# A change to a kernel

A Trainium2 kernel in raw Bass. Each change is traced through the code before it is run; then its result is given, and at the end why.

## The inputs

From the reference program:

~~~python
kernel_name = 'mk_decoder_preln_d2_seqx_r8_58d4a9'
~~~

The reference program's inputs, by name, type and shape:

~~~text
x: float32 [4, 512, 128]
ctx_1024: float32 [4, 32, 128]
fside_BxSxS2_0: float32 [4, 512, 32]
mask_Bx1xS2_ik0: int32 [4, 1, 32]
mask_BxSxS2_ik1: int32 [4, 512, 32]
L0_attn_w_qkv: float32 [128, 384]
L0_attn_wo: float32 [128, 128]
L0_attn_lambda_q1: float32 [8]
L0_attn_lambda_q2: float32 [8]
L0_attn_lambda_k1: float32 [8]
L0_attn_lambda_k2: float32 [8]
L0_attn_norm_w: float32 [16, 8]
L0_ffn_gate_w: float32 [8, 128]
L0_ffn_gate_up_proj: float32 [8, 128, 256]
L0_ffn_down_proj: float32 [8, 128, 128]
L1_attn_Wq: float32 [128, 1024]
L1_attn_Wk: float32 [128, 256]
L1_attn_Wv: float32 [128, 256]
L1_attn_Wo: float32 [1024, 128]
L1_xattn_wq_k: float32 [128, 128]
L1_xattn_wq_b: float32 [128]
L1_xattn_wk_k: float32 [128, 128]
L1_xattn_wk_b: float32 [128]
L1_xattn_wv_k: float32 [128, 128]
L1_xattn_wv_b: float32 [128]
L1_xattn_wo_k: float32 [128, 128]
L1_xattn_wo_b: float32 [128]
L1_ffn_wg_red: float32 [16, 128]
L1_ffn_wg: float32 [8, 16]
L1_ffn_w1: float32 [8, 128, 512]
L1_ffn_b1: float32 [8, 512]
L1_ffn_w2: float32 [8, 512, 128]
L1_ffn_b2: float32 [8, 128]
~~~

## The kernel

This version passes the check below. Parts that the changes do not touch are left out, as marked.

~~~python
from contextlib import ExitStack
import concourse.bass as bass
from concourse import mybir
F32 = mybir.dt.float32
BF16 = mybir.dt.bfloat16
I32 = mybir.dt.int32
ALU = mybir.AluOpType
ACT = mybir.ActivationFunctionType
AX_X = mybir.AxisListType.X
P = 128
B, S, D = 4, 512, 128
SB = S // P
NT = B * SB
KEYS = 32
# ... lines 15 to 22 left out
def wait(eng, sem, value):
    if isinstance(value, int) and value <= 0:
        return
    eng.wait_ge(sem, value)
def spread(ap, axis, n):
    ap = ap.unsqueeze(axis)
    shape = list(ap.shape)
    shape[axis] = n
    return ap.broadcast_to(shape)
class Scope:
# ... lines 33 to 39 left out
    def sb(self, name, shape, dt=F32):
        return self.ctx.enter_context(self.nc.sbuf_tensor(f"{self.prefix}_{name}", shape, dt))
    def ps(self, name, shape, dt=F32):
        return self.ctx.enter_context(self.nc.psum_tensor(f"{self.prefix}_{name}", shape, dt))
    def sem(self, name):
        self.sems.append(self.nc.alloc_semaphore(f"{self.prefix}_{name}"))
        return self.sems[-1]
    def block(self):
        return self.ctx.enter_context(self.nc.Block())
class Chain:
    def __init__(self, eng, sem):
        self.eng, self.sem, self.n = eng, sem, 0
    def __call__(self, ins):
        self.n += 1
        ins.then_inc(self.sem, 1)
        self.eng.wait_ge(self.sem, self.n)
class LayerNorm:
    EPS = 1e-5
    def __init__(self, sc, g, psum):
# ... lines 59 to 63 left out
        self.stat, self.aggr, self.eps = sc.sem("ln_stat"), sc.sem("ln_aggr"), sc.sem("ln_eps")
        self.rstd_s, self.norm = sc.sem("ln_rstd"), sc.sem("ln_norm")
        self.turned, self.xt = sc.sem("ln_turned"), sc.sem("ln_xt")
# ... lines 67 to 75 left out
    def gpsimd(self, pool):
        for b in range(B):
            t = slice(SB * b, SB * b + SB)
            pool.wait_ge(self.aggr, SB * (b + 1))
            pool.tensor_scalar(self.ve[:, t], self.mv[:, t, 1], self.EPS, None, ALU.add).then_inc(self.eps, 1)
            pool.wait_ge(self.eps, b + 1)
            pool.tensor_tensor(self.rstd[:, t], self.ve[:, t], self.g.mhalf[:, 0:SB], ALU.pow).then_inc(self.rstd_s, 1)
    def vector_norm(self, dve):
        for b in range(B):
            dve.wait_ge(self.rstd_s, b + 1)
            for n in range(SB * b, SB * b + SB):
                dve.tensor_scalar(self.g.XN[:, n, :], self.g.X[:, n, :], self.mv[:, n, 0:1],
                                  self.rstd[:, n:n + 1], ALU.subtract, ALU.mult).then_inc(self.norm, 1)
    def tensor(self, pe):
        for b in range(B):
# ... lines 91 to 95 left out
            last.then_inc(self.turned, 1)
    def scalar(self, act):
        for b in range(B):
            act.wait_ge(self.turned, b + 1)
            act.activation(self.g.XT[:, b * S:(b + 1) * S], self.psum[b % 2][:, :], ACT.Copy).then_inc(self.xt, 1)
    def ready(self, eng, b):
        eng.wait_ge(self.xt, b + 1)
# ... lines 103 to 105 left out
HD0 = D // H0
HALF = HD0 // 2
QUADS = 8
UNITS = B * QUADS
W0 = 32
SHIFT = 24
Q_SLOTS = {"hi": [(0, 3, 1)], "mid": [(3, 2, 1)], "lo": [(5, 1, 1)]}
K_SLOTS = {"hi": [(0, 2, 3), (5, 1, 1)], "mid": [(1, 2, 3)], "lo": [(2, 1, 1)]}
def stage_project0(nc, g, dram, out):
    with ExitStack() as ctx:
        sc = Scope(nc, ctx, "p0")
        bank = [sc.ps(f"bank{i}", [P, 512]) for i in range(2)]
        ln = LayerNorm(sc, g, [sc.ps(f"ln{i}", [P, 512]) for i in range(2)])
# ... lines 119 to 123 left out
        x_in = [sc.sem(f"x_in{b}") for b in range(B)]
        w_in, const, tok0, tok1, qkv, s_hi, s_v, s_rest, s_mid, s_lo = (
            sc.sem(n) for n in ("w_in", "const", "q_padded", "k_padded", "qkv", "hi_done", "v_done", "rest_done", "mid_done",
                                "lo_done"))
        placed = {n: sc.sem("placed_" + n) for n in ("pool", "act", "act_hi", "dve")}
        block = sc.block()
        def placements(n, which, part):
            buf = {"hi": hi, "mid": mid, "lo": lo}[part]
            tok, slots, col = {"q": (g.q_tok, Q_SLOTS, 0), "k": (g.k_tok, K_SLOTS, D)}[which]
            units = slice(QUADS * (n // SB), QUADS * (n // SB) + QUADS)
            dst = tok[:, units, n % SB, :].rearrange("p g (j s d) -> p g j s d", s=W0 // HALF, d=HALF)
            src = buf[:, n % 2, col:col + D].rearrange("p (g j d) -> p g j d", g=QUADS, d=HALF)
            return [(dst[:, :, :, s0:s0 + step * (count - 1) + 1:step, :], spread(src, 3, count))
# ... lines 137 to 150 left out
        def _(pool):
            pool.memset(g.mhalf[:, :], -0.5).then_inc(const, 1)
            pool.memset(g.ident[:, :], 0.0).then_inc(const, 1)
            pool.wait_ge(const, 2)
            pool.affine_select(out=g.ident[:, :], in_=g.ident[:, :], compare_op=ALU.not_equal, fill=1.0, base=0,
                               pattern=[[-1, P]], channel_multiplier=1).then_inc(const, 1)
            pool.wait_ge(const, 3)
            pool.tensor_copy(g.ident16[:, :], g.ident[:, :]).then_inc(const, 1)
            pool.iota(g.rank[:, :], pattern=[[-1, E]], base=E, channel_multiplier=0,
                      allow_small_or_imprecise_dtypes=True).then_inc(const, 1)
            ln.gpsimd(pool)
            v = g.q_tok[:, :, :, :].rearrange("p i t (j w) -> p (i t j) w", w=W0)
            pool.memset(v[:, :, SHIFT:W0], 0.0).then_inc(tok0, 1)
# ... lines 164 to 169 left out
        def _(dve):
            v = g.k_tok[:, :, :, :].rearrange("p i t (j w) -> p (i t j) w", w=W0)
            dve.memset(v[:, :, SHIFT:SHIFT + 3], 1.0).then_inc(tok1, 1)
            dve.memset(v[:, :, SHIFT + 3:W0], 0.0).then_inc(tok1, 1)
            ln.vector_stats(dve, lambda e, b: e.wait_ge(x_in[b], 16))
            ln.vector_norm(dve)
            for n in range(NT):
# ... lines 177 to 180 left out
                dve.tensor_tensor(rest[:, k, :], bank[k][:, 0:2 * D], hi[:, k, :], ALU.subtract).then_inc(s_rest, 1)
# ... lines 182 to 184 left out
                dve.tensor_tensor(lo[:, k, :], rest[:, k, :], mid[:, k, :], ALU.subtract).then_inc(s_lo, 1)
# ... lines 186 to 202 left out
                          start=True, stop=True).then_inc(qkv, 1)
        @block.scalar
        def _(act):
            def place_mid(n):
                act.wait_ge(s_mid, n + 1)
                for dst, src in single_placements(n, "q", "mid"):
                    last = act.activation(dst, src, ACT.Copy)
                last.then_inc(placed["act"], 1)
            ln.scalar(act)
            for n in range(NT):
                k = n % 2
                act.wait_ge(qkv, n + 1)
                act.activation(g.v_tok[:, QUADS * (n // SB):QUADS * (n // SB) + QUADS, n % SB, :],
                               bank[k][:, 2 * D:3 * D].rearrange("p (g w) -> p g w", g=QUADS), ACT.Copy).then_inc(s_v, 1)
                wait(act, placed["pool"], n - 1)
                wait(act, s_rest, n - 1)
                wait(act, placed["act_hi"], n - 1)
                act.activation(hi[:, k, :], bank[k][:, 0:2 * D], ACT.Copy).then_inc(s_hi, 1)
                if n:
                    place_mid(n - 1)
                act.wait_ge(s_hi, n + 1)
                for dst, src in single_placements(n, "k", "hi"):
                    last = act.activation(dst, src, ACT.Copy)
                last.then_inc(placed["act_hi"], 1)
            place_mid(NT - 1)
def stage_attention0(nc, g):
# ... lines 229 to 242 stand in the diff
        left = sc.sb("left", [P, SB, 4])
        o_sb = sc.sb("o_sb", [P, S])
        o_tok = [sc.sb(f"o_tok{i}", [P, SB * 4, HD0 + 1]) for i in range(2)]
        rsum = [sc.sb(f"rsum{i}", [P, SB * 4]) for i in range(2)]
        o_n = sc.sb("o_n", [P, SB * 4, HD0])
        lamv = sc.sb("lamv", [P, 4, HD0])
# ... lines 249 to 364 stand in the diff
            dve.reduce_sum(lams[:, 0:2], lamp[:, :, :], AX_X).then_inc(lam, 1)
            dve.wait_ge(lam, 3)
# ... lines 367 to 440 stand in the diff
            pool.wait_ge(lam, 5)
            def body(i, par, at):
# ... lines 443 to 457 stand in the diff
                    dst = g.a_unit[:, n, :, :, :].rearrange("p t h d -> p (t h) d")
                    pool.tensor_tensor(dst, o[:, :, 0, :], o[:, :, 1, :], ALU.add).then_inc(comb, 1)
            run(pool, body)
def stage_output0(nc, g):
    with ExitStack() as ctx:
        sc = Scope(nc, ctx, "o0")
        bank = [sc.ps(f"bank{i}", [P, SB, P]) for i in range(2)]
        sq = sc.sb("sq", [P, 2, S])
        ms = sc.sb("ms", [P, B, 64])
        rms = sc.sb("rms", [P, B, 64])
        rinv = sc.sb("rinv", [P, B, 64])
        nw = sc.sb("nw", [P, H0, HD0])
        nwt = sc.sb("nwt", [P, HD0, H0])
        normed = sc.sb("normed", [P, B, S])
        nw_in, s_sq, s_ss, s_ms, s_rt, s_ri, s_n1, s_n2, s_nw, s_mm, s_res, out_s = (sc.sem(n) for n in (
            "nw_in", "sq", "sumsq", "meansq", "root", "recip", "scaled", "normed", "nw", "projected", "residual",
            "out"))
        block = sc.block()
        @block.sync
        def _(sp):
            sp.dma_start(nw[:, :, :], g.dram["L0_attn_norm_w"].partition_broadcast(P)).then_inc(nw_in, 16)
        @block.gpsimd
        def _(pool):
            for b in range(B):
                wait(pool, s_ss, b - 1)
                a = g.a_unit[:, QUADS * b:QUADS * b + QUADS, :, :, :].rearrange("p g t h d -> p (g t h d)")
                pool.tensor_tensor(sq[:, b % 2, :], a, a, ALU.mult).then_inc(s_sq, 1)
        @block.vector
        def _(dve):
# ... lines 487 to 489 left out
            for b in range(B):
                dve.wait_ge(s_sq, b + 1)
                dve.reduce_sum(ms[:, b, :], sq[:, b % 2, :].rearrange("p (r d) -> p r d", d=HD0), AX_X).then_inc(s_ss, 1)
                dve.wait_ge(s_ss, b + 1)
                dve.tensor_scalar(ms[:, b, :], ms[:, b, :], 1.0 / HD0, 1e-6, ALU.mult, ALU.add).then_inc(s_ms, 1)
            dve.wait_ge(s_nw, 1)
            for b in range(B):
                dve.wait_ge(s_rt, b + 1)
                dve.reciprocal(rinv[:, b, :], rms[:, b, :]).then_inc(s_ri, 1)
                dve.wait_ge(s_ri, b + 1)
                a = g.a_unit[:, QUADS * b:QUADS * b + QUADS, :, :, :].rearrange("p g t h d -> p (g t h) d")
                dve.tensor_tensor(a, a, spread(rinv[:, b, :], 2, HD0), ALU.mult).then_inc(s_n1, 1)
                dve.wait_ge(s_n1, b + 1)
                v = normed[:, b, :].rearrange("p (d g h t) -> p d g h t", d=HD0, g=QUADS, h=2)
                for d in range(HD0):
                    last = dve.tensor_tensor(
                        v[:, d, :, :, :].rearrange("p g h t -> p g t h"),
                        g.a_unit[:, QUADS * b:QUADS * b + QUADS, :, :, d],
                        spread(nwt[:, d, :].rearrange("p (g h) -> p g h", h=2), 2, SB), ALU.mult)
                last.then_inc(s_n2, 1)
            for b in range(B):
                dve.wait_ge(s_mm, b + 1)
                x = g.X[:, SB * b:SB * b + SB, :]
                dve.tensor_tensor(x, x, bank[b % 2][:, :, :], ALU.add).then_inc(s_res, 1)
# ... lines 514 to 528 left out
def stage_cross0(nc, g):
    with ExitStack() as ctx:
        sc = Scope(nc, ctx, "c0")
        ln = LayerNorm(sc, g, [sc.ps(f"ln{i}", [P, 512]) for i in range(2)])
        logits = [sc.ps(f"logits{i}", [P, SB, KEYS]) for i in range(2)]
        wt_ps = [sc.ps(f"wt{i}", [P, P]) for i in range(2)]
        o_ps = [sc.ps(f"o{i}", [P, SB, D]) for i in range(2)]
        diag = sc.sb("diag", [P, B, SB, D])
        rows = sc.sb("rows", [KEYS, B, D])
# ... lines 538 to 540 left out
        nmax = sc.sb("nmax", [P, B, SB])
        rsum = sc.sb("rsum", [P, B, SB])
        wt = sc.sb("wt", [P, B, P])
        zero, ctx_in, mask_in, s_bias, s_ct, s_ctx, s_lg, s_l1, s_nm, s_z, s_e, s_sum, s_r, s_w, s_wt, s_o, s_x = (
            sc.sem(n) for n in ("zero", "ctx_in", "mask_in", "bias", "ctx_turned", "ctx_t", "logits", "biased",
                                "max", "shifted", "exp", "sum", "recip", "w_turned", "w_copied", "out", "residual"))
        block = sc.block()
        @block.sync
        def _(sp):
            sp.dma_start(rows[:, :, :], g.dram["ctx_1024"].rearrange("b k d -> k b d")).then_inc(ctx_in, 16)
            sp.dma_start(mask[:, :, :], g.dram["mask_Bx1xS2_ik0"].rearrange("b o k -> (o b) k").partition_broadcast(P)
                         ).then_inc(mask_in, 16)
            sp.wait_ge(zero, 1)
# ... lines 554 to 557 left out
        def _(pool):
            pool.memset(diag[:, :, :, :], 0.0).then_inc(zero, 1)
# ... lines 560 to 563 left out
        def _(dve):
# ... lines 565 to 567 left out
            for b in range(B):
                dve.wait_ge(s_lg, b + 1)
                dve.scalar_tensor_tensor(out=w[:, b], in0=logits[b % 2][:, :, :], scalar=float(D) ** -0.5,
                                         in1=spread(bias[:, b, :], 1, SB), op0=ALU.mult, op1=ALU.add).then_inc(s_l1, 1)
                dve.wait_ge(s_l1, b + 1)
                dve.tensor_reduce(nmax[:, b, :], w[:, b], AX_X, ALU.max, negate=True).then_inc(s_nm, 1)
                dve.wait_ge(s_nm, b + 1)
                dve.tensor_tensor(w[:, b], w[:, b], spread(nmax[:, b, :], 2, KEYS), ALU.add).then_inc(s_z, 1)
            for b in range(B):
                dve.wait_ge(s_e, b + 1)
                dve.reduce_sum(rsum[:, b, :], w[:, b], AX_X).then_inc(s_sum, 1)
            dve.wait_ge(s_sum, B)
            dve.reciprocal(rsum[:, :, :], rsum[:, :, :]).then_inc(s_r, 1)
            dve.wait_ge(s_r, 1)
            for b in range(B):
                dve.wait_ge(s_o, b + 1)
                for t in range(SB):
                    x = g.X[:, SB * b + t, :]
                    last = dve.scalar_tensor_tensor(out=x, in0=o_ps[b % 2][:, t, :], scalar=rsum[:, b, t:t + 1],
# ... lines 587 to 589 left out
        def _(pe):
# ... lines 591 to 604 left out
            for b in range(B):
# ... lines 606 to 608 left out
                pe.transpose(wt_ps[b % 2][:, :], w[:, b].rearrange("p t k -> p (t k)"), g.ident[:, :]).then_inc(s_w, 1)
# ... lines 610 to 614 left out
        def _(act):
            act.wait_ge(s_ct, 1)
            act.activation(g.ctx_t[:, :], wt_ps[0][:, :], ACT.Copy).then_inc(s_ctx, 1)
            ln.scalar(act)
            for b in range(B):
                act.wait_ge(s_z, b + 1)
                act.activation(w[:, b], w[:, b], ACT.Exp).then_inc(s_e, 1)
            for b in range(B):
                act.wait_ge(s_w, b + 1)
                act.activation(wt[:, b, :], wt_ps[b % 2][:, :], ACT.Copy).then_inc(s_wt, 1)
E = 8
class Router:
    def __init__(self, sc, g):
# ... lines 628 to 634 left out
        self.logit_s, self.shifted, self.exp, self.chain, self.done = (
            sc.sem(n) for n in ("rt_logits", "rt_shifted", "rt_exp", "rt_chain", "rt_done"))
    def scalar(self, act):
        act.wait_ge(self.shifted, 1)
        act.activation(self.p[:, :, :], self.p[:, :, :], ACT.Exp).then_inc(self.exp, 1)
    def softmax(self, dve, link, logits):
        dve.wait_ge(self.logit_s, 1)
        link(dve.tensor_reduce(self.v[:, :], logits, AX_X, ALU.max, negate=True))
        dve.tensor_tensor(self.p[:, :, :], logits, spread(self.v[:, :], 2, E), ALU.add).then_inc(self.shifted, 1)
        dve.wait_ge(self.exp, 1)
# ... lines 645 to 653 left out
    def top2(self, dve, logits, eps):
# ... lines 655 to 663 left out
        for last in (False, True):
# ... lines 665 to 669 left out
        dve.tensor_tensor(self.route[:, :, :].rearrange("p e n -> p n e"), self.p[:, :, :],
                          spread(self.v[:, :], 2, E), ALU.mult).then_inc(self.done, 1)
    def top1(self, dve, logits):
# ... lines 673 to 675 left out
        dve.tensor_tensor(self.route[:, :, :].rearrange("p e n -> p n e"), self.pick[0][:, :, :],
                          spread(self.score[:, :], 2, E), ALU.mult).then_inc(self.done, 1)
def stage_mixture0(nc, g):
    with ExitStack() as ctx:
        sc = Scope(nc, ctx, "m0")
# ... lines 681 to 692 left out
        w_in = [sc.sem(f"w_in{i}") for i in range(2)]
        gw_in, gw_t, gw_s, s_gu, s_silu, s_h, s_dn, s_x = (
            sc.sem(n) for n in ("gw_in", "gw_turned", "gw_copied", "gate_up", "silu", "hidden", "down",
# ... lines 696 to 698 left out
        def run(eng, body):
            body(0, True)
            with eng.Fori(1, E // 2) as r:
                body(r, False)
# ... lines 703 to 705 left out
            def body(r, first):
                for u in range(2):
                    e = 2 * r + u
                    if not first:
                        sp.wait_ge(s_dn, 4 * (e - 1))
                    sp.dma_start(wgu[u][:, :], g.dram["L0_ffn_gate_up_proj"][e]).then_inc(w_in[u], 16)
                    sp.dma_start(wdn[u][:, :], g.dram["L0_ffn_down_proj"][e]).then_inc(w_in[u], 16)
# ... lines 713 to 735 left out
            def body(r, first):
                for u in range(2 * B):
                    t = 2 * B * r + u
                    if u % B == 0:
                        pe.wait_ge(w_in[u // B], 32 * (r + 1))
                    wait(pe, s_silu, t - 1)
                    wait(pe, s_h, t - 1)
                    k, b = u % 2, u % B
                    for half, dst in ((0, gate[k]), (1, up[k])):
                        last = pe.matmul(dst[:, :], wgu[u // B][:, half * D:(half + 1) * D],
                                         g.XT[:, b * S:(b + 1) * S], start=True, stop=True)
                    last.then_inc(s_gu, 1)
                    if not (first and u == 0):
                        down_of(t - 1, (u - 1) % (2 * B))
# ... lines 750 to 757 left out
            def body(r, first):
                for u in range(2 * B):
                    t = 2 * B * r + u
                    act.wait_ge(s_gu, t + 1)
                    wait(act, s_h, t - 1)
                    act.activation(silu[u % 2][:, :], gate[u % 2][:, :], ACT.Silu).then_inc(s_silu, 1)
            run(act, body)
        @block.vector
        def _(dve):
# ... lines 767 to 770 left out
            def add(t, e, u):
# ... lines 772 to 778 left out
            def body(r, first):
                for u in range(2 * B):
                    t = 2 * B * r + u
                    dve.wait_ge(s_silu, t + 1)
                    wait(dve, s_dn, t - 1)
                    dve.tensor_tensor(hid[u % 2][:, :], silu[u % 2][:, :], up[u % 2][:, :],
                                      ALU.mult).then_inc(s_h, 1)
                    if not (first and u == 0):
                        add(t - 1, 2 * r + (u - 1) // B, (u - 1) % (2 * B))
# ... lines 788 to 792 left out
def stage_attention1(nc, g):
    with ExitStack() as ctx:
        sc = Scope(nc, ctx, "a1")
        score = [sc.ps(f"score{i}", [P, S]) for i in range(SB)]
        turn = [sc.ps(f"turn{i}", [P, S]) for i in range(2)]
        acc = sc.ps("acc", [P, S])
# ... lines 799 to 811 left out
        nmax = sc.sb("nmax", [P, 2, SB])
        rsum = sc.sb("rsum", [P, 2, SB])
# ... lines 814 to 822 left out
        N = UNITS1
        def run(eng, body):
            body(0, 0, 0)
            with eng.Fori(0, (N - 2) // 2) as r:
                for u in range(2):
                    body(2 * r + (1 + u), (1 + u) % 2, 1)
            body(N - 1, (N - 1) % 2, N - 1)
            body(N, N % 2, N)
        def has_unit(at): return at < N
        def has_next(at): return at + 1 < N
# ... lines 833 to 850 left out
            def body(i, par, at):
                if at + 2 < N:
                    sp.wait_ge(pj, 3 * (i + 1))
                    load(i + 2, par)
# ... lines 855 to 867 left out
            def body(i, par, at):
                if has_unit(at):
                    wait(pool, pvs, 2 * (i - 1))
                    pool.tensor_copy(v_s[par][:, :, :], vals[:, i, :, :]).then_inc(vcp, 1)
# ... lines 872 to 967 left out
        def _(act):
# ... lines 969 to 974 left out
            def copy_projection(i, par, which):
                act.wait_ge(pj, 3 * i + which + 1)
                if which == 0:
                    for j in range(2):
                        rows = slice(j * HD1, (j + 1) * HD1)
                        act.activation(k_s[par][j][rows, :], misc[rows, :], ACT.Copy,
                                       scale=float(HD1) ** -0.5).then_inc(pje, 1)
# ... lines 982 to 1002 left out
            def body(i, par, at):
                for m in range(GROUP):
                    for sb in range(SB):
                        if sb >= 2:
                            if m >= 1 and has_unit(at):
                                copy_turn(i, m - 1, sb)
                            if m == 0 and has_last(at):
                                copy_turn(i - 1, GROUP - 1, sb)
                        if has_unit(at):
                            exp_of(i, m, sb)
                        if m == 0 and sb == 1 and has_last(at):
                            copy_context(i - 1, 0)
                        if m == 2 and sb == 0 and has_last(at):
                            copy_context(i - 1, 1)
                        if m == 0 and sb == 2 and has_unit(at):
                            copy_projection(i, par, 2)
                        if m == 3 and sb == 1 and has_next(at):
                            copy_projection(i + 1, 1 - par, 0)
                        if m == 3 and sb == 3 and has_next(at):
                            copy_projection(i + 1, 1 - par, 1)
            run(act, body)
        @block.vector
        def _(dve):
# ... lines 1026 to 1030 left out
            def max_of(i, m, sb):
                width = (sb + 1) * P
                dve.wait_ge(s_s, 16 * i + 4 * m + sb + 1)
                dve.tensor_reduce(nmax[:, m % 2, sb:sb + 1], score[sb][:, 0:width], AX_X, ALU.max,
                                  negate=True).then_inc(mx, 1)
# ... lines 1036 to 1049 left out
            def body(i, par, at):
                for m in range(GROUP):
                    def before(sb):
                        if m >= 1 and has_unit(at):
                            copy_turn(i, m - 1, sb)
                        if m == 0 and has_last(at):
                            copy_turn(i - 1, GROUP - 1, sb)
# ... lines 1057 to 1081 left out
TURNS = HK // P
def stage_cross1(nc, g):
    with ExitStack() as ctx:
        sc = Scope(nc, ctx, "c1")
# ... lines 1086 to 1088 left out
        turn = [sc.ps(f"turn{i}", [P, TURNS, P]) for i in range(2)]
# ... lines 1090 to 1098 left out
        kt = sc.sb("kt", [P, B * KEYS])
# ... lines 1100 to 1104 left out
        nmax = sc.sb("nmax", [P, 3, H2])
        rsum = sc.sb("rsum", [P, 3, H2])
        on = [sc.sb(f"on{i}", [P, D]) for i in range(2)]
        ot = [sc.sb(f"ot{i}", [P, S]) for i in range(2)]
# ... lines 1109 to 1236 left out
        def _(dve):
# ... lines 1238 to 1250 left out
            for q in range(4):
                rows = slice(KEYS * q, KEYS * q + KEYS)
                for b in range(B):
                    dst = vd[rows, b, :].rearrange("p (a w) -> p a w", w=160)[:, :, q * HD2:(q + 1) * HD2]
                    src = o_ps[0][rows, b, :].rearrange("p (a w) -> p a w", w=KEYS)[:, :, q * HD2:(q + 1) * HD2]
                    add = bv[rows, :].rearrange("p (a w) -> p a w", w=KEYS)[:, :, q * HD2:(q + 1) * HD2]
# ... lines 1257 to 1306 left out
def stage_mixture1(nc, g):
    with ExitStack() as ctx:
        sc = Scope(nc, ctx, "m1")
# ... lines 1310 to 1341 left out
        def run(eng, body):
            body(0, True)
            with eng.Fori(1, E // 2) as r:
                body(r, False)
# ... lines 1346 to 1352 left out
            def body(r, first):
                for u in range(2):
                    e = 2 * r + u
                    if not first:
                        sp.wait_ge(s_dn, 4 * (e - 1))
                    sp.dma_start(w1[u][:, :], g.dram["L1_ffn_w1"][e]).then_inc(w_in[u], 16)
                    sp.dma_start(w2[u][:, :, :], g.dram["L1_ffn_w2"].rearrange("e (f p) d -> e p f d", p=P)[e]
                                 ).then_inc(w_in[u], 16)
# ... lines 1361 to 1398 left out
            def body(r, first):
                for u in range(2 * B):
                    t = 2 * B * r + u
                    if u % B == 0:
                        pe.wait_ge(w_in[u // B], 32 * (r + 1))
                    for f in range(FC):
                        v = FC * t + f
                        wait(pe, s_h, v - 3)
                        pe.matmul(up[f][:, :], w1[u // B][:, f * P:(f + 1) * P],
                                  g.XT[:, (u % B) * S:(u % B + 1) * S], start=True, stop=True).then_inc(s_up, 1)
                        if f >= 2:
                            if f == 2:
                                wait(pe, s_x, t - 1)
                            down_part(v - 2, f - 2, u, first, False)
                        elif not (first and u == 0):
                            down_part(v - 2, f + 2, (u - 1) % (2 * B), first, False)
# ... lines 1415 to 1436 left out
            def body(r, first):
                for u in range(2 * B):
                    t = 2 * B * r + u
                    if u % B == 0:
                        act.wait_ge(s_b1, 2 * r + u // B + 1)
                    for f in range(FC):
                        v = FC * t + f
                        act.wait_ge(s_up, v + 1)
                        if f >= 2:
                            wait(act, s_dn, t)
                        elif f == 0:
                            wait(act, s_dn, t - 1)
                        act.activation(hid[f][:, :], up[f][:, :], ACT.Gelu, bias=b1e[u // B][:, f:f + 1]
                                       ).then_inc(s_h, 1)
# ... lines 1451 to 1473 left out
            def body(r, first):
                for u in range(2 * B):
                    t = 2 * B * r + u
                    e = 2 * r + u // B
                    dve.wait_ge(s_dn, t + 1)
                    for i in range(SB):
                        n = SB * (u % B) + i
                        x = g.X[:, n, :]
                        last = dve.scalar_tensor_tensor(out=x, in0=down[u % 2][:, i, :],
                                                        scalar=rt.route[:, e, n:n + 1], in1=x, op0=ALU.mult,
                                                        op1=ALU.add)
                    last.then_inc(s_x, 1)
                    if u % B == 0:
                        dve.tensor_copy(b1e[1 - u // B][:, :], b1t[:, (e + 1) % E, :]).then_inc(s_b1, 1)
# ... lines 1488 to 1497 left out
        sc = Scope(nc, ctx, "st")
# ... lines 1499 to 1507 left out
        sc = Scope(nc, ctx, "g")
# ... lines 1509 to 1513 left out
        g.ident = sc.sb("ident", [P, P])
        g.ident16 = sc.sb("ident16", [P, P], BF16)
# ... lines 1516 to 1527 left out
                g.q_tok = s1.sb("q_tok", [P, UNITS, SB, 4 * W0], BF16)
# ... lines 1529 to 1549 left out
~~~

## The check

Each version is built for the chip and then run in the instruction-level simulator with its race detector on. The run must end, and the outputs must be finite and agree with the reference within bounds. A version can fail by a data race, a semaphore race, a deadlock, NaN or inf, wrong values, a read of memory that it has not written, or a refusal by the build. The simulator fills memory that was never written with NaN and refuses most reads of bytes that still belong to an earlier tile.

## Change 1, to the kernel above

~~~diff
--- before.py
+++ after.py
@@ -229,14 +229,13 @@
     with ExitStack() as ctx:
         sc = Scope(nc, ctx, "a0")
         rows = [sc.ps(f"rows{i}", [P, 2, S]) for i in range(2)]
-        turned = [sc.ps(f"turned{i}", [P, S]) for i in range(2)]
+        turned = [sc.ps(f"turned{i}", [P, S]) for i in range(3)]
         acc = sc.ps("acc", [P, S])
-        tp = sc.ps("tp", [P, 2 * S], BF16)
-        tpf = tp[:, :].bitcast(F32)
-        qk = [sc.sb(f"qk{i}", [P, 2, S], BF16) for i in range(2)]
+        rows16 = [r[:, 0, :].bitcast(BF16) for r in rows]
+        turned16 = [t[:, :].bitcast(BF16) for t in turned]
+        qk = [sc.sb(f"qk{i}", [P, 2, S], BF16) for i in range(4)]
         q2 = [sc.sb(f"q2{i}", [P, S], BF16) for i in range(2)]
-        k_rows = [sc.sb(f"k_rows{i}", [P, 4, S], BF16) for i in range(2)]
-        k_turn = [sc.sb(f"k_turn{i}", [P, 4, S], BF16) for i in range(2)]
+        qs = [sc.sb(f"qs{i}", [P, SB, 4 * W0], BF16) for i in range(2)]
         probs = sc.sb("probs", [P, 8, S])
         vg = [sc.sb(f"vg{i}", [P, SB, 2, 32]) for i in range(2)]
         nmax = [sc.sb(f"nmax{i}", [P, SB, 4]) for i in range(2)]
@@ -249,116 +248,130 @@
         lamp = sc.sb("lamp", [P, 2, HD0])
         lams = sc.sb("lams", [P, 4])
         neglam = sc.sb("neglam", [P, 1])
-        (kq_t, kq, kr, kt, row, mx, cut, nm, q2_t, q2_s, t_s, ex, pv, os_, ot, on, rl, vgs, comb, pc, zero0, zero, vzero, lam_in,
-         lam) = (sc.sem(n) for n in (
-            "kq_turned", "kq_copied", "k_rows_in", "k_turn_in", "row_scores", "row_max", "shift_cut", "shift_placed",
-            "q2_turned", "q2_copied", "turned_scores", "exp_done", "pv_done", "acc_copied", "out_turned",
-            "out_copied", "recip_done", "v_placed", "combined", "pool_chain", "zeroed_first", "zeroed", "v_zeroed", "lam_in", "lam"))
+        (row_in, row_out, turn_in, turn_out, cut, nm, pv, os_, rl, vgs, comb, pc, vzero, lam_in, lam) = (
+            sc.sem(n) for n in (
+                "rows_filled", "rows_read", "turned_filled", "turned_read", "shift_cut", "shift_placed", "pv_done",
+                "acc_copied", "recip_done", "v_placed", "combined", "pool_chain", "v_zeroed", "lam_in", "lam"))
         block = sc.block()
         N = UNITS
+        FOUR = 4
         def run(eng, body):
             for i in range(-1, 3):
-                body(i, i % 2, i)
-            with eng.Fori(0, (N - 4) // 2) as r:
-                for u in range(2):
-                    body(2 * r + (3 + u), (3 + u) % 2, 3)
+                body(i, i % FOUR, i)
+            with eng.Fori(0, (N - 4) // FOUR) as r:
+                for u in range(FOUR):
+                    body(FOUR * r + (3 + u), (3 + u) % FOUR, 3)
             for i in range(N - 1, N + 2):
-                body(i, i % 2, i)
+                body(i, i % FOUR, i)
         def has_row(at): return 0 <= at < N
         def has_next(at): return at + 1 < N
         def has_turn(at): return 0 <= at - 1 < N
         def has_out(at): return 0 <= at - 2 < N
+        def before(at): return at if at == 3 else at - 1
+        def row_items(at):
+            early = [("max", 4)] if has_row(at) else []
+            turn = [("turn", 0)] if has_next(at) else []
+            late = [("max", p) for p in range(5, 8)] if has_row(at) else []
+            return early + turn + late + ([("next", p) for p in range(4)] if has_next(at) else [])
+        def row_item(i, par, at, what):
+            x = row_items(at).index(what)
+            return (x, x % 2) if at < 0 else (5 + 9 * i + x, (5 + par + x) % 2)
+        def turn_items(at):
+            out = []
+            for k in range(16):
+                out += [("exp", k)] if has_turn(at) else []
+                out += [("out", 0)] if k == 8 and has_out(at) else []
+                out += [("shift", 0)] if k == 12 and has_row(at) else []
+            return out
+        def turn_item(i, at, what):
+            x = turn_items(at).index(what)
+            skip = {1: 1, N + 1: -1}.get(at, 0)
+            first = 0 if at <= 1 else 18 * (i - 1)
+            return first + skip + x, (skip + x) % 3
         @block.sync
         def _(sp):
             for n, name in enumerate(("L0_attn_lambda_q1", "L0_attn_lambda_k1", "L0_attn_lambda_q2",
                                       "L0_attn_lambda_k2")):
                 sp.dma_start(lamv[:, n, :], g.dram[name].partition_broadcast(P)).then_inc(lam_in, 16)
-            sp.wait_ge(zero0, 1)
-            def body(i, par, at):
-                if at == 0:
-                    sp.wait_ge(zero, 3)
-                if has_row(at):
-                    wait(sp, t_s, 16 * (i - 1))
-                    for j in range(4):
-                        q = slice(32 * j, 32 * j + 32)
-                        sp.dma_start(k_turn[par][q, j, :], qk[par][q, 1, :]).then_inc(kt, 16)
-                if has_next(at):
-                    wait(sp, kq, i + 2)
-                    for j in range(4):
-                        q = slice(32 * j, 32 * j + 32)
-                        sp.dma_start(k_rows[1 - par][q, j, :], qk[1 - par][q, 1, :]).then_inc(kr, 16)
-            run(sp, body)
         @block.tensor
         def _(pe):
-            def pv_group(i, par, tb):
-                pe.wait_ge(ex, 16 * i + 4 * tb + 4)
+            def pv_group(i, par, at, tb):
+                n, _ = turn_item(i + 1, at, ("exp", 4 * tb + 3))
+                pe.wait_ge(turn_out, n + 1)
                 if tb == 0:
                     wait(pe, os_, i)
                     pe.wait_ge(vgs, i + 1)
                 for j in range(4):
-                    last = pe.matmul(acc[32 * j:32 * j + 32, :], vg[par][:, tb, j // 2, :],
+                    last = pe.matmul(acc[32 * j:32 * j + 32, :], vg[par % 2][:, tb, j // 2, :],
                                      probs[:, (tb % 2) * 4 + j, :], start=(tb == 0), stop=(tb == SB - 1))
                 last.then_inc(pv, 1)
-            def row_pair(i, par, p):
-                if p == 0:
-                    pe.wait_ge(kr, 64 * (i + 1))
-                wait(pe, mx, 8 * i + p - 1)
-                sb = p // 2
-                for jj in range(2):
-                    last = pe.matmul(rows[p % 2][:, jj, :], qk[par][:, 0, sb * P:(sb + 1) * P],
-                                     k_rows[par][:, (p % 2) * 2 + jj, :], start=True, stop=True)
-                last.then_inc(row, 1)
-            def turn_tile(i, par, k):
+            def row_tile(i, par, n, buf, p, jj):
+                if jj == 0:
+                    wait(pe, row_out, n - 1)
+                sb, j = p // 2, (p % 2) * 2 + jj
+                q = slice(32 * j, 32 * j + 32)
+                last = pe.matmul(rows[buf][:, jj, :], qk[par][q, 0, sb * P:(sb + 1) * P], qk[par][q, 1, :],
+                                 start=True, stop=True)
+                if jj == 1:
+                    last.then_inc(row_in, 1)
+            def turn_tile(i, par, at, k):
+                n, buf = turn_item(i, at, ("exp", k))
                 if k == 0:
-                    pe.wait_ge(q2_s, i + 1)
-                    pe.wait_ge(kt, 64 * (i + 1))
-                wait(pe, ex, 16 * i + k - 1)
-                tb, j = k // 4, k % 4
-                pe.matmul(turned[k % 2][:, :], k_turn[par][:, j, tb * P:(tb + 1) * P], q2[par][:, :],
-                          start=True, stop=True).then_inc(t_s, 1)
+                    m, _ = turn_item(i - 1, before(at), ("shift", 0))
+                    pe.wait_ge(turn_out, m + 1)
+                wait(pe, turn_out, n - 2)
+                tb, j = k // 4, (k + 2) % 4
+                q = slice(32 * j, 32 * j + 32)
+                u = (par - 1) % FOUR
+                pe.matmul(turned[buf][:, :], qk[u][q, 1, tb * P:(tb + 1) * P], q2[u % 2][q, :],
+                          start=True, stop=True).then_inc(turn_in, 1)
             def body(i, par, at):
-                for s in range(8):
+                for k in range(16):
+                    s, jj = k // 2, k % 2
                     if has_turn(at):
-                        turn_tile(i - 1, 1 - par, 2 * s)
-                    if s == 0 and has_next(at):
-                        wait(pe, q2_s, i)
-                    if s == 6 and has_row(at):
+                        turn_tile(i, par, at, k)
+                    if k == 8 and has_out(at):
+                        n, buf = turn_item(i, at, ("out", 0))
+                        wait(pe, turn_out, n - 2)
+                        pe.wait_ge(os_, i - 1)
+                        for t in range(SB):
+                            last = pe.transpose(turned[buf][:, t * P:(t + 1) * P], o_sb[:, t * P:(t + 1) * P],
+                                                g.ident[:, :])
+                        last.then_inc(turn_in, 1)
+                    if k == 12 and has_row(at):
+                        n, buf = turn_item(i, at, ("shift", 0))
+                        wait(pe, turn_out, n - 2)
                         pe.wait_ge(nm, i + 1)
-                        if has_out(at):
-                            pe.wait_ge(on, i - 1)
-                        if has_next(at):
-                            pe.wait_ge(kq, i + 2)
+                        for t in range(SB):
+                            last = pe.transpose(turned16[buf][:, t * P:(t + 1) * P], qs[par % 2][:, t, :],
+                                                g.ident16[:, :])
+                        last.then_inc(turn_in, 1)
+                    if k == 1 and has_next(at):
+                        n, _ = row_item(i, par, at, ("turn", 0))
+                        wait(pe, row_out, n - 1)
                     if s < 4 and has_row(at):
-                        row_pair(i, par, 4 + s)
+                        n, buf = row_item(i, par, at, ("max", 4 + s))
+                        row_tile(i, par, n, buf, 4 + s, jj)
                     if s >= 4 and has_next(at):
-                        row_pair(i + 1, 1 - par, s - 4)
-                    if s == 0 and has_next(at):
+                        n, buf = row_item(i, par, at, ("next", s - 4))
+                        if k == 8:
+                            m, _ = row_item(i, par, at, ("turn", 0))
+                            pe.wait_ge(row_out, m + 1)
+                        row_tile(i + 1, (par + 1) % FOUR, n, buf, s - 4, jj)
+                    if k == 1 and has_next(at):
+                        _, buf = row_item(i, par, at, ("turn", 0))
                         for half, tok in enumerate((g.q_tok, g.k_tok)):
                             for t in range(SB):
-                                last = pe.transpose(tp[:, half * S + t * P:half * S + (t + 1) * P],
+                                last = pe.transpose(rows16[buf][:, half * S + t * P:half * S + (t + 1) * P],
                                                     tok[:, i + 1, t, :], g.ident16[:, :])
-                        last.then_inc(kq_t, 1)
-                    if s == 6 and has_row(at):
-                        for t in range(SB):
-                            last = pe.transpose(tp[:, t * P:(t + 1) * P], g.q_tok[:, i, t, :], g.ident16[:, :])
-                        last.then_inc(q2_t, 1)
-                    if has_turn(at):
-                        turn_tile(i - 1, 1 - par, 2 * s + 1)
-                    if s == 1 and has_out(at):
-                        pv_group(i - 2, par, SB - 1)
-                    if s in (3, 5, 7) and has_turn(at):
-                        pv_group(i - 1, 1 - par, s // 2 - 1)
-                    if s == 2 and has_out(at):
-                        pe.wait_ge(os_, i - 1)
-                        if has_next(at):
-                            pe.wait_ge(kq, i + 2)
-                        for t in range(SB):
-                            last = pe.transpose(tpf[:, t * P:(t + 1) * P], o_sb[:, t * P:(t + 1) * P], g.ident[:, :])
-                        last.then_inc(ot, 1)
+                        last.then_inc(row_in, 1)
+                    if k == 3 and has_out(at):
+                        pv_group(i - 2, par, before(at), SB - 1)
+                    if k in (7, 11, 15) and has_turn(at):
+                        pv_group(i - 1, (par - 1) % FOUR, at, k // 4 - 1)
             run(pe, body)
         @block.vector
         def _(dve):
-            dve.memset(k_rows[0][:, :, :], 0.0).then_inc(zero0, 1)
             dve.wait_ge(lam_in, 64)
             dve.tensor_tensor(lamp[:, :, :], lamv[:, 0:4:2, :], lamv[:, 1:4:2, :], ALU.mult).then_inc(lam, 1)
             dve.wait_ge(lam, 1)
@@ -367,74 +380,65 @@
             dve.tensor_tensor(lams[:, 0:1], lams[:, 3:4], lams[:, 2:3], ALU.subtract).then_inc(lam, 1)
             dve.wait_ge(lam, 4)
             dve.tensor_scalar(neglam[:, :], lams[:, 0:1], -0.8, None, ALU.add).then_inc(lam, 1)
-            def pair_max(i, par, p):
-                dve.wait_ge(row, 8 * i + p + 1)
-                dve.tensor_reduce(nmax[par][:, p // 2, (p % 2) * 2:(p % 2) * 2 + 2], rows[p % 2][:, :, :], AX_X,
-                                  ALU.max, negate=True).then_inc(mx, 1)
+            def pair_max(par, n, buf, p):
+                dve.wait_ge(row_in, n + 1)
+                dve.tensor_reduce(nmax[par % 2][:, p // 2, (p % 2) * 2:(p % 2) * 2 + 2], rows[buf][:, :, :], AX_X,
+                                  ALU.max, negate=True).then_inc(row_out, 1)
             def body(i, par, at):
-                if has_row(at):
-                    pair_max(i, par, 4)
-                if has_next(at):
-                    dve.wait_ge(kq_t, i + 2)
-                    wait(dve, row, 8 * i)
-                    wait(dve, kt, 64 * i)
-                    dve.tensor_copy(qk[1 - par][:, :, :], tp[:, :].rearrange("p (a s) -> p a s", a=2)).then_inc(kq, 1)
-                if has_row(at):
-                    for p in range(5, 8):
-                        pair_max(i, par, p)
-                    base = 3 * i
-                    v = g.q_tok[:, i, :, :].rearrange("p t (j w) -> p t j w", w=W0)
-                    dve.wait_ge(mx, 8 * i + 8)
-                    dve.tensor_copy(v[:, :, :, SHIFT], nmax[par][:, :, :]).then_inc(cut, 1)
-                    dve.wait_ge(cut, base + 1)
-                    dve.tensor_tensor(left[:, :, :], nmax[par][:, :, :], v[:, :, :, SHIFT],
-                                      ALU.subtract).then_inc(cut, 1)
-                    dve.wait_ge(cut, base + 2)
-                    dve.tensor_copy(v[:, :, :, SHIFT + 1], left[:, :, :]).then_inc(cut, 1)
-                    dve.wait_ge(cut, base + 3)
-                    dve.tensor_tensor(v[:, :, :, SHIFT + 2], left[:, :, :], v[:, :, :, SHIFT + 1],
-                                      ALU.subtract).then_inc(nm, 1)
-                if has_next(at):
-                    for p in range(4):
-                        pair_max(i + 1, 1 - par, p)
+                for what, p in row_items(at):
+                    n, buf = row_item(i, par, at, (what, p))
+                    if what == "turn":
+                        dve.wait_ge(row_in, n + 1)
+                        dve.tensor_copy(qk[(par + 1) % FOUR][:, :, :],
+                                        rows16[buf][:, :].rearrange("p (a s) -> p a s", a=2)).then_inc(row_out, 1)
+                    elif what == "max":
+                        pair_max(par, n, buf, p)
+                    else:
+                        pair_max(par + 1, n, buf, p)
                 if has_out(at):
-                    dve.wait_ge(on, i - 1)
+                    n, _ = turn_item(i, at, ("out", 0))
+                    dve.wait_ge(turn_out, n + 1)
                     wait(dve, comb, i - 3)
-                    dve.reciprocal(rsum[par][:, :], o_tok[par][:, :, HD0]).then_inc(rl, 1)
+                    dve.reciprocal(rsum[par % 2][:, :], o_tok[par % 2][:, :, HD0]).then_inc(rl, 1)
             run(dve, body)
         @block.scalar
         def _(act):
             act.wait_ge(lam, 2)
             act.activation(lams[:, 2:4], lams[:, 0:2], ACT.Exp).then_inc(lam, 1)
             def body(i, par, at):
-                for k in range(16):
-                    if has_turn(at):
-                        act.wait_ge(t_s, 16 * (i - 1) + k + 1)
+                for what, k in turn_items(at):
+                    n, buf = turn_item(i, at, (what, k))
+                    act.wait_ge(turn_in, n + 1)
+                    if what == "exp":
+                        tb, j = k // 4, (k + 2) % 4
                         if k % 4 == 0:
-                            wait(act, pv, 4 * (i - 1) + k // 4 - 1)
-                        act.activation(probs[:, k % 8, :], turned[k % 2][:, :], ACT.Exp,
-                                       scale=float(HD0) ** -0.5).then_inc(ex, 1)
-                    if k == 3 and has_out(at):
+                            wait(act, pv, 4 * (i - 1) + tb - 1)
+                        act.activation(probs[:, (tb % 2) * 4 + j, :], turned[buf][:, :], ACT.Exp,
+                                       scale=float(HD0) ** -0.5).then_inc(turn_out, 1)
+                    elif what == "out":
+                        wait(act, comb, i - 3)
+                        act.activation(o_tok[par % 2][:, :, :],
+                                       turned[buf][:, :].rearrange("p (n w) -> p n w", w=32)[:, :, 0:HD0 + 1],
+                                       ACT.Copy).then_inc(turn_out, 1)
+                    else:
+                        act.activation(q2[par % 2][:, :], turned16[buf][:, 0:S], ACT.Copy).then_inc(turn_out, 1)
+                    if what == "exp" and k == 5 and has_out(at):
                         act.wait_ge(pv, 4 * (i - 1))
-                        wait(act, ot, i - 2)
                         act.activation(o_sb[:, :], acc[:, :], ACT.Copy).then_inc(os_, 1)
-                    if k == 7 and has_out(at):
-                        act.wait_ge(ot, i - 1)
-                        wait(act, comb, i - 3)
-                        act.activation(o_tok[par][:, :, :],
-                                       tpf.rearrange("p (n w) -> p n w", w=32)[:, :, 0:HD0 + 1],
-                                       ACT.Copy).then_inc(on, 1)
-                    if k == 14 and has_row(at):
-                        act.wait_ge(q2_t, i + 1)
-                        act.activation(q2[par][:, :], tp[:, 0:S], ACT.Copy).then_inc(q2_s, 1)
-            run(act, body)
+            def last(i, par, at):
+                act.wait_ge(pv, 4 * (i - 1))
+                act.activation(o_sb[:, :], acc[:, :], ACT.Copy).then_inc(os_, 1)
+                n, buf = turn_item(i, at, ("out", 0))
+                act.wait_ge(turn_in, n + 1)
+                act.activation(o_tok[par % 2][:, :, :],
+                               turned[buf][:, :].rearrange("p (n w) -> p n w", w=32)[:, :, 0:HD0 + 1],
+                               ACT.Copy).then_inc(turn_out, 1)
+            run(act, lambda i, par, at: last(i, par, at) if has_out(at) and not has_turn(at) else body(i, par, at))
         @block.gpsimd
         def _(pool):
             for par in range(2):
                 pool.memset(vg[par][:, :, :, :], 0.0).then_inc(vzero, 1)
             pool.wait_ge(vzero, 2)
-            for buf in (k_turn[0], k_rows[1], k_turn[1]):
-                pool.memset(buf[:, :, :], 0.0).then_inc(zero, 1)
             for par in range(2):
                 pool.memset(vg[par][:, :, :, HD0:HD0 + 1], 1.0).then_inc(pc, 1)
             pool.wait_ge(pc, 2)
@@ -443,15 +447,30 @@
                 if has_row(at):
                     wait(pool, pv, 4 * (i - 1))
                     v = g.v_tok[:, i, :, :].rearrange("p t (h d) -> p t h d", d=HD0)
-                    pool.tensor_copy(vg[par][:, :, :, 0:HD0], v).then_inc(vgs, 1)
+                    pool.tensor_copy(vg[par % 2][:, :, :, 0:HD0], v).then_inc(vgs, 1)
+                    base = 4 * i
+                    pool.tensor_copy(qs[par % 2][:, :, :], g.q_tok[:, i, :, :]).then_inc(cut, 1)
+                    v = qs[par % 2][:, :, :].rearrange("p t (j w) -> p t j w", w=W0)
+                    n, _ = row_item(i, par, at, ("max", 7))
+                    pool.wait_ge(row_out, n + 1)
+                    pool.wait_ge(cut, base + 1)
+                    pool.tensor_copy(v[:, :, :, SHIFT], nmax[par % 2][:, :, :]).then_inc(cut, 1)
+                    pool.wait_ge(cut, base + 2)
+                    pool.tensor_tensor(left[:, :, :], nmax[par % 2][:, :, :], v[:, :, :, SHIFT],
+                                       ALU.subtract).then_inc(cut, 1)
+                    pool.wait_ge(cut, base + 3)
+                    pool.tensor_copy(v[:, :, :, SHIFT + 1], left[:, :, :]).then_inc(cut, 1)
+                    pool.wait_ge(cut, base + 4)
+                    pool.tensor_tensor(v[:, :, :, SHIFT + 2], left[:, :, :], v[:, :, :, SHIFT + 1],
+                                       ALU.subtract).then_inc(nm, 1)
                 if has_out(at):
                     n = i - 2
                     base = 2 + 2 * n
                     pool.wait_ge(rl, i - 1)
-                    half2 = rsum[par][:, :].rearrange("p (n a) -> p n a", a=2)[:, :, 1]
+                    half2 = rsum[par % 2][:, :].rearrange("p (n a) -> p n a", a=2)[:, :, 1]
                     pool.tensor_tensor(half2, half2, neglam[:, 0:1].broadcast_to([P, 2 * SB]), ALU.mult).then_inc(pc, 1)
                     pool.wait_ge(pc, base + 1)
-                    pool.tensor_tensor(o_n[:, :, :], o_tok[par][:, :, 0:HD0], spread(rsum[par][:, :], 2, HD0),
+                    pool.tensor_tensor(o_n[:, :, :], o_tok[par % 2][:, :, 0:HD0], spread(rsum[par % 2][:, :], 2, HD0),
                                        ALU.mult).then_inc(pc, 1)
                     pool.wait_ge(pc, base + 2)
                     o = o_n[:, :, :].rearrange("p (n a) d -> p n a d", a=2)
~~~

### Trace

1. The hunks, in diff order.
- PSUM: `tp`/`tpf` go, `turned` grows to three, and `rows16`/`turned16` are bf16 views.
- SBUF: `qk` has four buffers, `qs` is new, and `k_rows`/`k_turn` go.
- Semaphores: `row_in/row_out` and `turn_in/turn_out` replace many. `run` unrolls by four, with item-numbering helpers.
- Sync: the copies of K go.
- PE: K=32 matmuls on `qk[q,...]`; transposes go into `rows16`/`turned16`, those of `o_sb` into `turned`.
- Vector: the shift cutting goes.
- Scalar: follows `turn_items`; a separate `last` serves the final trip.
- Pool: makes `qs` and cuts the shift; the zeroing memsets of `k_rows`/`k_turn` go.

2. PSUM space. `rows` is 2 × 4 KiB = 4 banks, `turned` is 3 and `acc` is 1: 8 banks, exactly the 16 KiB per partition. `rows16` is 512 fp32 read as 1024 bf16, one bank, and the two transposed halves fill it. SBUF shrinks: 32 KiB of `k_rows`/`k_turn` leave, 4 KiB of `qk` and 2 KiB of `qs` arrive.

3. Trips. N = 32. `range(-1, 3)` gives -1..2; seven loop trips of four give 3..30; the tail gives 31, 32, 33. `par` equals i % 4 throughout, and `turn_tile` reads `qk[(par - 1) % FOUR]`, the buffer of unit i-1.

4. Do row numbers agree with the increments? Trip -1 has turn, next0..3: items 0..4. Trip 0 has nine: 5..13. Trip i starts at 5+9i, whose parity is that of 5+par. Trip 31 has four. PE order is max4, turn (both by k=1), max5..7, next0..3, the order Vector walks. An item's buffer was last used at n-2, and `wait(pe, row_out, n - 1)` asks for exactly that release. At k=8, `row_out >= m + 1` makes the new `qk` visible. The row numbering holds.

5. Turn numbers. Trip 0: shift is item 0. Trip 1: items 1..17 (`skip` 1). Trip 2: 18..35. Trip i starts at 18(i-1), a multiple of 3. Trip 32: 17 items from 558 to 574. Trip 33: 576-1 = 575, buffer 2. The count is contiguous, and `wait(pe, turn_out, n - 2)` frees the buffer used at n-3.

6. Are the K=32 operands legal? They start at 0/32/64/96, which the Trainium skill's TensorE page permits as row positions. Its PSUM page warns against two row tiles in one bank at once. `jj` 0 and 1 lie in different banks of `rows[buf]`, and each `turned` buffer is a bank whose reuse waits for `turn_out`. No two row tiles share a bank unordered.

7. Did dropping the padding change the arithmetic? The contraction covers block j alone on both operands, where formerly zeros covered the rest. Exp order (k+2)%4 is the same j in `turn_tile` and in the `probs` index. The values match.

8. Pool against Vector on `nmax`. Vector's `next` items of trip i write `nmax[(i+1)%2]`, which Pool read for unit i-1. PE at trip i-1, k=12, waits `nm >= i` before issuing those later matmuls, and Vector waits for their `row_in`. Ordered.

9. `qs`: Pool at trip i first waits `pv >= 4(i-1)`. The last such group is at PE trip i, k=3, after the transposes of trip i-2; the skill says matmuls complete in program order. Pool's own steps wait on `cut` base+1..base+4, and four increments occur per trip. `left` is next written only after `row_out` of the following max7, which follows PE's `nm` wait. `q2` is rewritten only after `turn_in` of the shift, behind the tiles of unit i-2.

10. `probs`, `acc`, `o_sb`. At trip i, exp k=8 waits `pv >= 4(i-1)+1`, met by the group at PE k=7. That group wants exp 3 and `os_ >= i-1`; Scalar copies `acc` after exp 5, whose `pv` need is PE k=3. `o_sb` is rewritten after Scalar has waited `turn_in` of the previous out item, so its transposes are done. No cycle appears: Pool's shift needs only the previous trip's `rl`, which Vector gives without later Pool work.

11. `o_tok`. In ordinary trips Scalar has `wait(act, comb, i - 3)` before writing `o_tok[par % 2]`. `comb` reaches i-1 at the end of Pool's trip i, so i-3 means trip i-2, the former user of that buffer, has finished. Does the final trip keep this?

12. `run(act, ...)` sends at = 33 to `last`, since has_out(33) is true and has_turn(33) is false. Its waits are `pv >= 128` and `turn_in >= 576`; it has no `comb` wait. It writes `o_tok[33 % 4 % 2]` = `o_tok[1]`. The previous contents are unit 29's, written at trip 31 and read by Vector's reciprocal and by Pool's `pool.tensor_tensor(o_n[:, :, :], o_tok[par % 2][:, :, 0:HD0], ...)` at trip 31. `comb >= 30` would cover them.

13. Does another path order it? Scalar's last `comb` wait, at trip 32, is for 29, unit 28. PE's last Pool waits are `nm >= 32` and `vgs >= 32`; both are raised in Pool's trip 31 before its has_out part. Pool's trip 32 raises only `pc` and `comb`. Vector raises `row_out` for max7 at trip 31 before its has_out part, and afterwards only `rl`, which Pool alone awaits. Vector's wait `comb >= 30` at trip 33 comes on another engine, after Scalar's `turn_out`. The loop has ended at trip 30, and nothing else reaches Scalar. So Scalar's write in `last` is unordered with Pool's and Vector's trip-31 reads of `o_tok[1]`.

14. In time the reads should normally be long finished, as all of trip 32 intervenes on Scalar, so wrong numbers are unlikely. But elapsed time is no ordering.

15. Weighing. Numbering, banks, shapes and remaining reuses hold. The fault on every schedule is the missing ordering on `o_tok[1]` in the last trip: Scalar writes unit 31 against Pool's and Vector's reads of unit 29. The forecast is a reported data race; a pass remains possible if the detector judges by actual overlap.

Verdict before the run: it fails with a data race (chance of passing: 21 in 100).

### Result

The version failed with a data race.

~~~text
RaceCondition: Single-core race (core 0)
WRITE(a0_o_tok1) without proper synchronization with prior op READ(a0_o_tok1) which is DVE instruction #468, but this WRITE is only synchronized with DVE instructions through #467.
Prior Instruction I-2194 : DVE Reciprocal wait:S[a0_combined]>=28 out=[dt.float32@a0_rsum1_set:[[16, 128], [1, 16]]] in=[dt.float32@a0_o_tok1_set+8:[[144, 128], [9, 16]]]  update:S[a0_recip_done]++1
Current Instruction I-2747 : ACT Activation wait:S[a0_turned_filled]>=576 out=[dt.float32@a0_o_tok1_set:[[144, 128], [1, 144]]] in=[dt.float32@a0_turned2_set:[[512, 128], [32, 16], [1, 9]], 0, 1, 0] func=ActivationFunctionType.Copy  update:S[a0_turned_read]++1
~~~

## Trying a fix

Steps 12 and 13 found this fault: I-2747, ACT waiting only for `a0_turned_filled` >= 576, is the `o_tok[1]` write in `last`; I-2194 is Vector's trip-31 reciprocal. `last` has to wait for `comb` >= 30, which also covers Pool's read.

~~~diff
--- before.py
+++ after.py
@@ -431,4 +431,5 @@
                 n, buf = turn_item(i, at, ("out", 0))
                 act.wait_ge(turn_in, n + 1)
+                wait(act, comb, i - 3)
                 act.activation(o_tok[par % 2][:, :, :],
                                turned[buf][:, :].rearrange("p (n w) -> p n w", w=32)[:, :, 0:HD0 + 1],
~~~

At i = 33 the new wait asks for `comb` >= 30, raised by Pool in trip 31 after its `o_tok[1]` read and after `rl` >= 30, which follows Vector's reciprocal. Both readers are then ordered before the write. Pool's trip 31 needs nothing from Scalar's trip 33, so no deadlock arises. The race stood almost at the stage's end; the remaining risk is a fault in a later check or in the output values. Chance of passing: 90 in 100.

The patched version passed the check.

The pass confirms that `wait(act, comb, i - 3)` removes the reported race and brings no deadlock; the patched version was not run on a chip. It cures the fault with the wait that the ordinary path has. It gives up no part of the change, only the freedom to write before Pool's trip-31 combine.

## Why change 1 failed

The message shows the checker's rule: a write must be synchronized with another engine's prior read of the same bytes. The Trainium skill's architecture page likewise says that engines synchronize only through semaphores. Before the change, one Scalar body served every trip, and its `k == 7` branch kept the `comb` wait in the final one.

On a chip the hazard is real by that rule, but trip 32's work lies between, so whether damage would ever show is not run.

The trace in hindsight. The forecast was right, and by the true cause; steps 12 and 13 decided it. The message names the Vector reader; Pool's read, which the trace also found unordered, is not in it. One printed figure is false: step 2 says 32 KiB of `k_rows`/`k_turn` leave SBUF, but four buffers of 4 × 512 bf16 are 4 KiB each, so 16 KiB per partition leave. SBUF still shrinks, and the verdict does not rest on it. Step 10 is too narrow where it says that Pool's shift needs only the previous trip's `rl`: Pool's trip i also waits for `pv` >= 4(i-1) and for `row_out` of max7. PE issues the work behind both before its `nm` wait at k=12, so these waits close no cycle. The result settles the doubt in step 15: the detector judges by synchronization, not by actual overlap. Step 6's row-tile reading and the other reuse arguments agree with the pass of the patched version, which keeps those lines; for the chip they remain not run.

To carry over. When a prologue or epilogue trip gets its own function beside the loop body, compare its waits with the body's for each buffer it writes, and follow the earlier readers' semaphores to see whether any reaches the writer.
